# A change to a kernel

A Trainium2 kernel in raw Bass. Each change is traced through the code before it is run; then its result is given, and at the end why.

## The inputs

The reference program's inputs, by name, type and shape:

~~~text
L0_attn_x: float32 [16, 256, 128]
L0_attn_W_in: float32 [384, 128]
L0_attn_W_out: float32 [128, 128]
L0_ffn_W1: float32 [8, 128, 512]
L0_ffn_b1: float32 [8, 512]
L0_ffn_W2: float32 [8, 512, 128]
L0_ffn_b2: float32 [8, 128]
L0_ffn_Wr: float32 [128, 8]
L0_ffn_br: float32 [8]
L1_attn_norm_w: float32 [128]
L1_attn_in_w: float32 [256, 128]
L1_attn_in_b: float32 [256]
L1_attn_gate_w: float32 [256, 128]
L1_attn_gate_b: float32 [256]
L1_attn_b_w: float32 [256, 256]
L1_attn_b_b: float32 [256]
L1_attn_c_w: float32 [256, 256]
L1_attn_c_b: float32 [256]
L1_attn_d_w: float32 [256, 256]
L1_attn_d_b: float32 [256]
L1_attn_out_w: float32 [128, 256]
L1_attn_out_b: float32 [128]
L1_attn_a_log: float32 [256]
L1_ffn_Wq: float32 [128, 2560]
L1_ffn_Wkv: float32 [128, 5120]
L1_ffn_Ws: float32 [128, 40]
L1_ffn_Wd: float32 [128, 40]
L1_ffn_Wo: float32 [64, 640]
L2_attn_wq: float32 [128, 64]
L2_attn_wk: float32 [128, 64]
L2_attn_wv: float32 [128, 64]
L2_attn_fcq_w: float32 [64, 1024]
L2_attn_fcq_b: float32 [1024]
L2_attn_fck_w: float32 [64, 1024]
L2_attn_fck_b: float32 [1024]
L2_attn_fcv_w: float32 [64, 1024]
L2_attn_fcv_b: float32 [1024]
L2_attn_fco_w: float32 [1024, 128]
L2_attn_fco_b: float32 [128]
L2_ffn_Wg: float32 [128, 8]
L2_ffn_W1: float32 [8, 128, 256]
L2_ffn_b1: float32 [8, 256]
L2_ffn_W2: float32 [8, 256, 128]
L2_ffn_b2: float32 [8, 128]
L3_attn_Wq: float32 [128, 128]
L3_attn_Wk: float32 [128, 128]
L3_attn_Wv: float32 [128, 128]
L3_attn_Wb: float32 [4, 128]
L3_attn_conv_q: float32 [128, 4]
L3_attn_conv_k: float32 [128, 4]
L3_attn_conv_v: float32 [128, 4]
L3_attn_fir_s: float32 [4, 32, 3]
L3_attn_fir_m: float32 [4, 32, 15]
L3_attn_fir_l: float32 [4, 32, 63]
L3_attn_gate_w: float32 [4, 5, 128]
L3_attn_gate_b: float32 [4, 5]
L3_attn_log_temp: float32 [4, 1]
L3_attn_eps_param: float32 [4, 1]
L3_attn_norm_w: float32 [32]
L3_attn_Wo: float32 [128, 128]
L3_ffn_Wg: float32 [128, 8]
L3_ffn_W_in: float32 [8, 128, 512]
L3_ffn_W_out: float32 [8, 256, 128]
~~~

## The kernel

This version passes the check below. Parts that the changes do not touch are left out, as marked.

~~~python
import numpy as np
import concourse.bass as bass
from concourse import mybir
from contextlib import ExitStack
F32 = mybir.dt.float32
ALU = mybir.AluOpType
ACT = mybir.ActivationFunctionType
AX = mybir.AxisListType
P = 128
BATCH, SEQ = 16, 256
TOKENS = BATCH * SEQ
GW = 512
GROUPS = TOKENS // GW
BPG = GW // SEQ
TPG = GW // P
TILES = TOKENS // P
EXPERTS = 8
HOP = 150.0
TABLES = {"Exp": 1, "Ln": 2, "Gelu": 3, "Silu": 4, "Sigmoid": 5}
expected = {}
def due(after):
    return max([expected.get((id(s), v), 0.0) for s, v in flat(after)], default=0.0)
def width(ap):
    return int(np.prod(ap.shape[1:]))
class Engine:
    latest = 0.0
    def __init__(self, name, ctx, nc):
        self.name, self.ctx, self.nc = name, ctx, nc
        self.queue, self.seen = [], {}
        self.sem, self.count = None, 0
        self.clock = 0.0
    def phase(self, label):
        self.sem = self.ctx.enter_context(self.nc.semaphore(f"{self.name}_{label}"))
        self.count = 0
    def wait(self, after):
        self.clock = max(self.clock, due(after) + HOP)
        for token in flat(after):
            sem, value = token
            if self.seen.get(id(sem), 0) < value:
                self.seen[id(sem)] = value
                self.queue.append(lambda eng, s=sem, v=value: eng.wait_ge(s, v))
    def run(self, emit, after=(), signal=True, cost=100.0):
        self.wait(after)
        self.clock += cost
        if not signal:
            self.queue.append(emit)
            return None
        self.count += 1
        sem = self.sem
        self.queue.append(lambda eng: emit(eng).then_inc(sem, 1))
        expected[(id(sem), self.count)] = self.clock
        Engine.latest = max(Engine.latest, self.clock)
        return (sem, self.count)
    def play(self, eng):
        for item in self.queue:
            item(eng)
def flat(after):
    if after is None:
        return []
    if isinstance(after, tuple) and len(after) == 2 and isinstance(after[1], int):
        return [after]
    return [t for a in after for t in flat(a)]
class Slot:
    def __init__(self, tensor, index):
        self.tensor, self.index, self.after = tensor, index, []
    def __getitem__(self, key):
        return self.tensor[key]
class Pool:
    def __init__(self, slots):
        self.free = list(slots)
        self.slots = len(self.free)
    def take(self):
        assert self.free, ("no buffer is free here", self.slots)
        best = min(range(len(self.free)), key=lambda n: due(self.free[n].after))
        return self.free.pop(best)
    def put(self, slot, readers):
        slot.after = flat(readers)
        self.free.append(slot)
class Lane:
    def __init__(self, pieces):
        self.pieces, self.current, self.ready = list(pieces), None, 0.0
    def may_step(self):
        return self.current is not None or (len(self.pieces) > 0 and self.pieces[0][0]())
    def step(self):
        if self.current is None:
            self.current = self.pieces.pop(0)[1]()
        Engine.latest = 0.0
        needs = next(self.current, "end")
        self.ready = due(needs) if needs not in (None, "end") else Engine.latest
        if needs == "end":
            self.current = None
    def over(self):
        return self.current is None and not self.pieces
def run_lanes(k, *lanes):
    while not all(lane.over() for lane in lanes):
        able = [lane for lane in lanes if lane.may_step()]
        assert able, "no lane may go on"
        now = k.T.clock
        ready = [lane for lane in able if lane.ready <= now]
        (ready[0] if ready else min(able, key=lambda lane: lane.ready)).step()
def staged(units, *stages):
    last = max(lag for lag, _ in stages)
    for n in range(len(units) + last):
        for lag, f in reversed(stages):
            if 0 <= n - lag < len(units):
                f(units[n - lag])
        yield [units[n + 1 - lag]["t"] for lag, _ in stages if 0 <= n + 1 - lag < len(units) and "t" in units[n + 1 - lag]]
class Kernel:
    def __init__(self, nc, ins, out):
        self.nc, self.ins, self.out = nc, ins, out
        self.ctx = ExitStack()
        self.V = Engine("vector", self.ctx, nc)
        self.A = Engine("scalar", self.ctx, nc)
        self.G = Engine("gpsimd", self.ctx, nc)
        self.T = Engine("tensor", self.ctx, nc)
        self.D = Engine("sync", self.ctx, nc)
        self.stores = []
        self.table = 0
    def sb(self, name, shape, dt=F32):
        return self.ctx.enter_context(self.nc.sbuf_tensor(name, shape, dt))
    def phase(self, label):
        for e in (self.V, self.A, self.G, self.T):
            e.phase(label)
    def load(self, name, pairs, after=()):
        sem = self.ctx.enter_context(self.nc.semaphore(f"load_{name}"))
        self.D.wait(after)
        for dst, src in pairs:
            self.D.queue.append(lambda eng, d=dst, s=src: eng.dma_start(d, s).then_inc(sem, 16))
        return (sem, 16 * len(pairs))
    def mm(self, products, after=(), start=True, stop=True):
        self.T.wait(after)
        token = None
        n = len(products)
        for i, (o, l, r) in enumerate(products):
            token = self.T.run(lambda eng, o=o, l=l, r=r, a=(start and i == 0), z=(stop and i == n - 1):
                               eng.matmul(o, l, r, start=a, stop=z, skip_group_check=True),
                               signal=(i == n - 1), cost=width(o) * 4 / 2.4)
        return token
    def mms(self, products, after=()):
        self.T.wait(after)
        token = None
        for i, (o, l, r) in enumerate(products):
            token = self.T.run(lambda eng, o=o, l=l, r=r: eng.matmul(o, l, r, start=True, stop=True,
                                                                     skip_group_check=True),
                               signal=(i == len(products) - 1), cost=width(o) * 4 / 2.4)
        return token
    def turn(self, pairs, after=()):
        self.T.wait(after)
        token = None
        for i, (o, a) in enumerate(pairs):
            k = a.shape[0]
            token = self.T.run(lambda eng, o=o, a=a, k=k: eng.transpose(o, a, self.ident[0:k, 0:k]),
                               signal=(i == len(pairs) - 1), cost=width(o) * 2 / 2.4)
        return token
    def tt(self, out, a, b, op, after=(), on=None):
        return (on or self.V).run(lambda eng: eng.tensor_tensor(out, a, b, op), after,
                                  cost=(70 + 2.1 * width(out) if on is self.G else 70 + 1.05 * width(out)))
    def ts(self, out, a, s1, s2, op0, op1=None, after=(), on=None):
        if op1 is None:
            return (on or self.V).run(lambda eng: eng.tensor_scalar(out, a, s1, None, op0), after, cost=70 + 0.7 * width(out))
        return (on or self.V).run(lambda eng: eng.tensor_scalar(out, a, s1, s2, op0, op1), after, cost=70 + 0.7 * width(out))
    def recip(self, out, a, after=()):
        return self.V.run(lambda eng: eng.reciprocal(out, a), after, cost=70 + 6.3 * width(out))
    def stt(self, out, a, s, b, op0, op1, after=()):
        return self.V.run(lambda eng: eng.scalar_tensor_tensor(out=out, in0=a, scalar=s, in1=b, op0=op0, op1=op1), after, cost=70 + 1.05 * width(out))
    def red(self, out, a, op, after=(), negate=False):
        return self.V.run(lambda eng: eng.tensor_reduce(out, a, AX.X, op, negate=negate), after, cost=70 + 1.05 * width(a))
    def scan(self, out, decay, add, after=()):
        return self.V.run(lambda eng: eng.tensor_tensor_scan(out, decay, add, 0.0, ALU.mult, ALU.add), after, cost=70 + 2.1 * width(out))
    def act(self, out, a, func, bias=None, scale=1.0, accum=None, after=()):
        def emit(eng):
            kw = {"scale": scale}
            if bias is not None:
                kw["bias"] = bias
            if accum is not None:
                kw["accum_out"] = accum
            return eng.activation(out, a, func, **kw)
        table = TABLES.get(func.name, self.table)
        switch, self.table = (0.0 if table == self.table else 1300.0), table
        return self.A.run(emit, after, cost=switch + 180 + (100 if accum is not None else 0) + 0.83 * width(out))
    def vcopy(self, out, a, after=(), on=None):
        return (on or self.V).run(lambda eng: eng.tensor_copy(out, a), after, cost=70 + 1.05 * width(out))
    def acopy(self, out, a, after=(), scale=1.0):
        return self.act(out, a, ACT.Copy, scale=scale, after=after)
    def fill(self, out, value, after=(), on=None):
        return (on or self.G).run(lambda eng: eng.memset(out, value), after)
    def keep_where(self, ap, pattern, base, mult, op, fill, after=()):
        return self.G.run(lambda eng: eng.affine_select(out=ap, in_=ap, compare_op=op, fill=fill, base=base,
                                                        pattern=pattern, channel_multiplier=mult), after)
    def setup(self):
        self.xT = self.sb("x_channels", [P, TOKENS])
        self.xn = self.sb("normed_channels", [P, TOKENS])
        self.ident = self.sb("identity", [P, P])
        self.mean_w = self.sb("mean_weights", [P, P])
        self.eps = self.sb("eps_columns", [P, 4])
        self.scratch = Pool([Slot(self.sb(f"scratch{i}", [P, GW]), i) for i in range(SCRATCH)])
        self.banks = Pool([Slot(self.ctx.enter_context(self.nc.psum_tensor(f"bank{i}", [P, GW], F32)), i)
                           for i in range(8)])
        self.gate_slots = Pool([Slot(self.sb(f"gate_tile{i}", [P, GW]), i) for i in range(GATE_SLOTS)])
        for slot in self.gate_slots.free:
            slot.sem, slot.landed = self.ctx.enter_context(self.nc.semaphore(f"gate_tile{slot.index}")), 0
        self.stats = Pool([Slot(self.sb(f"stats{i}", [P, 16]), i) for i in range(12)])
        self.phase("setup")
        t = [self.fill(self.ident[:, :], 0.0),
             self.fill(self.mean_w[:, :], 1.0 / P)]
        for i, e in enumerate((1e-5, 1e-6, 0.0, 1.0)):
            t.append(self.fill(self.eps[:, i:i + 1], e))
        a = self.keep_where(self.ident[:, :], [[-1, P]], 0, 1, ALU.not_equal, 1.0, after=t)
        self.const = [a, t]
        for e in (self.V, self.A, self.T):
            e.wait(self.const)
        self.x_ready = [self.load(f"x{g}", [(self.cols(self.xT, g), self.ins["x"][:, g * GW:(g + 1) * GW])])
                        for g in range(GROUPS)]
        self.xn_ready = [None] * GROUPS
        self.t_acc = [None] * GROUPS
        self.xn_read = [[] for _ in range(GROUPS)]
    def cols(self, t, g):
        return t[:, g * GW:(g + 1) * GW]
    def layernorm(self, g):
        x, xn = self.cols(self.xT, g), self.cols(self.xn, g)
        mean, sq, var = self.banks.take(), self.scratch.take(), self.banks.take()
        t_mean = self.mm([(mean[:, :], self.mean_w[:, :], x)], after=[mean.after, self.x_ready[g]])
        yield
        t_d = self.tt(xn, x, mean[:, :], ALU.subtract, after=[t_mean, self.xn_read[g]])
        yield
        self.banks.put(mean, t_d)
        t_sq = self.act(sq[:, :], xn, ACT.Square, after=[t_d, sq.after])
        yield
        t_var = self.mm([(var[:, :], self.mean_w[:, :], sq[:, :])], after=[t_sq, var.after])
        yield
        t_r = self.inverse_root(sq[:, :], var, self.eps[:, 0:1], t_var)
        yield
        self.xn_ready[g] = self.tt(xn, xn, sq[:, :], ALU.mult, after=[t_r, t_d])
        self.scratch.put(sq, self.xn_ready[g])
        self.xn_read[g] = []
        yield
    def inverse_root(self, out, bank, eps, after):
        t = self.act(out, bank[:, :], ACT.Ln, bias=eps, after=after)
        self.banks.put(bank, t)
        return self.act(out, out, ACT.Exp, scale=-0.5, after=t)
    def first_layernorm(self):
        if self.first_layer:
            for g in range(0, GROUPS, 4):
                run_lanes(self, *[Lane([(lambda: True, lambda h=h: self.layernorm(h))]) for h in range(g, g + 4)])
    def one_hot_first(self, mask, score, tmp, col, weight, n, w, after):
        v3 = lambda a: a.rearrange("p (n w) -> p n w", w=w)
        b = lambda c: c.unsqueeze(2).to_broadcast([P, n, w])
        t = self.red(col, v3(score), ALU.max, after=after)
        t = self.tt(v3(tmp), v3(score), b(col), ALU.is_equal, after=t)
        t = self.tt(tmp, tmp, weight, ALU.mult, after=t)
        t = self.red(col, v3(tmp), ALU.max, after=t)
        t = self.tt(v3(mask), v3(tmp), b(col), ALU.is_equal, after=t)
        return t
    def softmax_experts(self, name, Wr, after, bias=None):
        N = TILES * EXPERTS
        bank = self.banks.take()
        t = self.mms([(bank[:, i * EXPERTS:(i + 1) * EXPERTS], self.xn[:, i * P:(i + 1) * P], Wr)
                      for i in range(TILES)], after=[bank.after, after, self.xn_ready])
        v3 = lambda a: a.rearrange("p (n w) -> p n w", w=EXPERTS)
        bc = lambda c: c.unsqueeze(2).to_broadcast([P, TILES, EXPERTS])
        lg, pr, col = self.scratch.take(), self.scratch.take(), self.scratch.take()
        l, p, c = lg[:, 0:N], pr[:, 0:N], col[:, 0:TILES]
        if bias is None:
            t = self.vcopy(l, bank[:, 0:N], after=[t, lg.after])
        else:
            t = self.tt(v3(l), v3(bank[:, 0:N]), bias.unsqueeze(1).to_broadcast([P, TILES, EXPERTS]), ALU.add,
                        after=[t, lg.after])
        self.banks.put(bank, t)
        t = self.red(c, v3(l), ALU.max, after=[t, col.after])
        t = self.tt(v3(l), v3(l), bc(c), ALU.subtract, after=t)
        t_e = self.act(p, l, ACT.Exp, after=[t, pr.after])
        t = self.red(c, v3(p), ALU.add, after=[t_e, t])
        t = self.recip(c, c, after=t)
        t = self.tt(v3(p), v3(p), bc(c), ALU.mult, after=t)
        self.scratch.put(col, t)
        return lg, pr, t
    def gates_to_rows(self, gates, label, after):
        rows = self.nc.dram_tensor(f"gate_rows_{label}", (EXPERTS, TOKENS), F32).ap()
        sem = self.ctx.enter_context(self.nc.semaphore(f"gate_rows_{label}"))
        for g in range(GROUPS):
            bank, gt = self.banks.take(), self.scratch.take()
            t = self.turn([(bank[0:EXPERTS, i * P:(i + 1) * P],
                            gates[:, (TPG * g + i) * EXPERTS:(TPG * g + i + 1) * EXPERTS]) for i in range(TPG)],
                          after=[bank.after, after])
            t = self.vcopy(gt[0:EXPERTS, :], bank[0:EXPERTS, :], after=[t, gt.after])
            self.banks.put(bank, t)
            self.D.wait(t)
            self.D.queue.append(lambda eng, g=g, gt=gt: eng.dma_start(rows[:, g * GW:(g + 1) * GW], gt[0:EXPERTS, :])
                                .then_inc(sem, 16))
            self.scratch.put(gt, (sem, 16 * GROUPS))
        self.stores.append((sem, 16 * GROUPS))
        return rows, (sem, 16 * GROUPS)
    def gate_tile(self, rows, t_rows, e, g):
        slot = self.gate_slots.take()
        slot.landed += 16
        self.D.wait([t_rows, slot.after])
        src = rows[e:e + 1, g * GW:(g + 1) * GW].broadcast_to([P, GW])
        self.D.queue.append(lambda eng: eng.dma_start(slot[:, :], src).then_inc(slot.sem, 16))
        slot.token = (slot.sem, slot.landed)
        return slot
    def experts(self, g, rows, acc, nf, hidden, gated, W2, b2, after, ahead=4):
        x = self.cols(self.xn, g)
        units = [{"e": e, "f": f} for e in range(EXPERTS) for f in range(nf)]
        gates, used = {}, {e: [] for e in range(EXPERTS)}
        def fetch(u):
            if u["f"] == 0:
                gates[u["e"]] = self.gate_tile(*rows, u["e"], g)
        def up(u):
            u.update(hidden(u["e"], u["f"], x))
        def times_gate(u):
            e = u["e"]
            u["t"] = gated(u, gates[e])
            used[e].append(u["t"])
            if u["f"] == nf - 1:
                self.gate_slots.put(gates[e], used[e])
        def down(u):
            n = u["e"] * nf + u["f"]
            tok = self.mm([(acc[:, :], W2(u["e"], u["f"]), u["slot"][:, :])], after=[u["t"]] + ([acc.after] if n == 0 else []),
                          start=(n == 0), stop=(n == len(units) - 1 and b2 is None))
            self.scratch.put(u["slot"], tok)
            self.t_acc[g] = tok
        yield from staged(units, (0, fetch), (ahead, up), (ahead + 1, times_gate), (ahead + 4, down))
        if b2 is not None:
            gt = self.gate_slots.take()
            gt.landed += 16
            self.D.wait(gt.after)
            self.D.queue.append(lambda eng: eng.dma_start(gt[0:EXPERTS, :], rows[0][:, g * GW:(g + 1) * GW]).then_inc(gt.sem, 16))
            self.t_acc[g] = self.mm([(acc[:, :], b2, gt[0:EXPERTS, :])], after=[(gt.sem, gt.landed), after], start=False)
            self.gate_slots.put(gt, self.t_acc[g])
    def gate_and_add(self, g, acc, t_acc, s, silu=None):
        x = self.cols(self.xT, g)
        if silu is None:
            sl = self.scratch.take()
            t = self.act(sl[:, :], acc[:, :], ACT.Silu, after=[t_acc, sl.after])
            self.banks.put(acc, t)
        else:
            sl, t = silu, t_acc
        t = self.tt(sl[:, :], sl[:, :], s[:, :], ALU.mult, after=[t, s.token])
        self.scratch.put(s, t)
        self.x_ready[g] = self.tt(x, x, sl[:, :], ALU.add, after=t)
        self.scratch.put(sl, self.x_ready[g])
        self.xn_read[g] = [t_acc, s.token]
        if self.last_layer:
            self.D.wait(self.x_ready[g])
            sem = self.ctx.enter_context(self.nc.semaphore(f"store_group{g}"))
            self.D.queue.append(lambda eng: eng.dma_start(self.out[:, g * GW:(g + 1) * GW], x).then_inc(sem, 16))
            self.stores.append((sem, 16))
        else:
            yield
            yield from self.layernorm(g)
    def banks_readers(self):
        return [s.after for s in self.banks.free + self.scratch.free + self.stats.free]
    def finish(self):
        self.D.wait(self.stores)
        with self.nc.Block() as block:
            block.sync(self.D.play)
            block.vector(self.V.play)
            block.scalar(self.A.play)
            block.gpsimd(self.G.play)
            block.tensor(self.T.play)
        self.ctx.close()
LAYERS = [3]
SCRATCH = 38
REGION_WORDS = (10300, 12200)
GATE_SLOTS = 4
L0_HEADS = 16
L0_DH = P // L0_HEADS
L0_ORDERS = (1, 2, 3, 4, 5)
L0_FF = 4
def chebyshev_weights():
    order = 6
    alpha = (np.arange(order, dtype=np.float32) + 1.0) ** (-1.5)
    tail = np.flip(np.cumsum(np.flip(alpha)))
    beta = np.concatenate([np.zeros(1, np.float32), tail[1:].astype(np.float32), np.zeros(order - 1, np.float32)])
    return beta / beta.sum()
def layer0(k, region):
    nc, ins = k.nc, k.ins
    beta = chebyshev_weights()
    assert [i for i in range(len(beta)) if beta[i] != 0] == list(L0_ORDERS)
    k.phase("L0")
    take = region.take
    W1 = take("p (e f) -> p e f", e=EXPERTS, f=512)
    W2 = take("p (e c d) -> p e c d", e=EXPERTS, c=L0_FF, d=P)
    b1 = take("p (n) -> p n", n=EXPERTS * L0_FF)
    b2 = take("p (n) -> p n", n=P)[0:EXPERTS, :]
    Wr = take("p (n) -> p n", n=EXPERTS)
    br = take("p (n) -> p n", n=EXPERTS)
    Win = take("p (n) -> p n", n=3 * P)
    Wout = take("p (n) -> p n", n=P)
    NO = len(L0_ORDERS)
    rows = NO * L0_HEADS
    head_sum = take("p (o r) -> p o r", o=NO, r=rows)
    head_back = take("p (n) -> p n", n=P)[0:rows, :]
    ones = take("p (n) -> p n", n=SEQ)
    gates = take("p (n) -> p n", n=TILES * EXPERTS)
    weight = take("p (n w) -> p n w", n=TILES, w=EXPERTS)
    small = k.load("L0_small", [(Wr, ins["L0_Wr"][:, :]), (br, ins["L0_br"][:, :].broadcast_to([P, EXPERTS])),
                                (Win, ins["L0_Win"][:, :]), (Wout, ins["L0_Wout"][:, :]), (b1, ins["L0_b1"][:, :]),
                                (b2, ins["L0_b2"][:, :])], after=region.free_after)
    big = k.load("L0_experts", [(W1[:, e, :], ins["L0_W1"][e, :, :]) for e in range(EXPERTS)] +
                 [(W2[:, e, :, :], ins["L0_W2"][e, :, :].rearrange("(c p) d -> p c d", p=P)) for e in range(EXPERTS)])
    t = [k.fill(head_sum, 0.0, after=region.free_after), k.fill(ones, 1.0)]
    const = [t[1]]
    for o in range(NO):
        v = head_sum[:, o, o * L0_HEADS:(o + 1) * L0_HEADS]
        t1 = k.fill(v, 1.0, after=t)
        t2 = k.keep_where(v, [[-L0_DH, L0_HEADS]], 0, 1, ALU.is_ge, 0.0, after=t1)
        const.append(k.keep_where(v, [[L0_DH, L0_HEADS]], L0_DH - 1, -1, ALU.is_ge, 0.0, after=t2))
    hb = head_back.rearrange("p (h d) -> p h d", d=L0_DH)
    bank, buf = k.banks.take(), k.scratch.take()
    t0 = k.ts(buf[:, 0:rows], head_sum[:, 0, :], float(beta[L0_ORDERS[0]]), None, ALU.mult, after=[const, buf.after])
    for o in range(1, NO):
        t0 = k.stt(buf[:, 0:rows], head_sum[:, o, :], float(beta[L0_ORDERS[o]]), buf[:, 0:rows], ALU.mult, ALU.add, after=t0)
    t0 = k.turn([(bank[0:rows, 0:P], buf[:, 0:rows])], after=[bank.after, t0])
    t0 = k.vcopy(head_back, bank[0:rows, 0:P], after=t0)
    k.banks.put(bank, t0)
    k.scratch.put(buf, t0)
    for e in range(EXPERTS):
        const.append(k.fill(weight[:, :, e:e + 1], float(EXPERTS - e)))
    const.append(t0)
    k.T.wait(const)
    k.V.wait(const)
    k.first_layernorm()
    W = TILES * EXPERTS
    lg, pr, t_p = k.softmax_experts("L0", Wr, small, bias=br)
    tmp, col = k.scratch.take(), k.scratch.take()
    t = k.one_hot_first(gates, lg[:, 0:W], tmp[:, 0:W], col[:, 0:TILES], weight.rearrange("p n w -> p (n w)"),
                        TILES, EXPERTS, after=[t_p, tmp.after, col.after])
    t_gates = k.tt(gates, gates, pr[:, 0:W], ALU.mult, after=[t, t_p])
    for s in (lg, pr, tmp, col):
        k.scratch.put(s, t_gates)
    gate_rows = k.gates_to_rows(gates, "L0", t_gates)
    def attention(g):
        x = k.cols(k.xn, g)
        k.T.wait(small)
        xs = []
        for i in range(2):
            b, s = k.banks.take(), k.scratch.take()
            t = k.mm([(b[:, :], Win[:, i * P:(i + 1) * P], x)], after=[b.after, k.xn_ready[g]])
            yield
            t = k.act(s[:, :], b[:, :], ACT.Copy, scale=float(1.0 / np.sqrt(np.float32(L0_DH))), after=[t, s.after])
            yield
            k.banks.put(b, t)
            t = k.ts(s[:, :], s[:, :], -1.0 + 1e-6, 1.0 - 1e-6, ALU.max, ALU.min, after=t)
            xs.append((s, t))
            yield
        b, v = k.banks.take(), k.scratch.take()
        t = k.mm([(b[:, :], Win[:, 2 * P:3 * P], x)], after=b.after)
        yield
        t_v = k.acopy(v[:, :], b[:, :], after=[t, v.after])
        k.banks.put(b, t_v)
        yield
        prev, cur, dbl = [None, None], [xs[0], xs[1]], []
        for s, t in xs:
            d = k.scratch.take()
            dbl.append((d, k.ts(d[:, :], s[:, :], 2.0, None, ALU.mult, after=[t, d.after])))
        num = k.scratch.take()
        sums = [k.banks.take(), k.banks.take()]
        t_num = None
        t_sum = [None, None]
        for o in range(NO):
            if o > 0:
                for i in range(2):
                    n = k.scratch.take()
                    (cs, ct), (ds, dt) = cur[i], dbl[i]
                    t = k.tt(n[:, :], ds[:, :], cs[:, :], ALU.mult, after=[ct, dt, n.after])
                    if prev[i] is None:
                        t = k.ts(n[:, :], n[:, :], -1.0, None, ALU.add, after=t)
                    else:
                        ps, pt = prev[i]
                        t = k.tt(n[:, :], n[:, :], ps[:, :], ALU.subtract, after=[t, pt], on=k.G)
                        k.scratch.put(ps, [t, t_sum[i], t_num])
                    prev[i], cur[i] = cur[i], (n, t)
            for i in range(2):
                s, t = cur[i]
                t_sum[i] = k.mm([(sums[i][0:rows, :], head_sum[:, o, :], s[:, :])],
                                after=[t] + ([sums[i].after] if o == 0 else []), start=(o == 0), stop=(o == NO - 1))
            yield
            kv, cu = k.scratch.take(), k.scratch.take()
            t = k.tt(kv[:, :], cur[1][0][:, :], v[:, :], ALU.mult, after=[cur[1][1], t_v, kv.after])
            t_c = [k.scan(cu[:, j * SEQ:(j + 1) * SEQ], ones, kv[:, j * SEQ:(j + 1) * SEQ], after=[t, cu.after])
                   for j in range(BPG)]
            dst = num if o == 0 else kv
            t = k.stt(dst[:, :], cur[0][0][:, :], float(beta[L0_ORDERS[o]]), cu[:, :], ALU.mult, ALU.mult,
                      after=[t_c, cur[0][1]] + ([num.after] if o == 0 else []))
            t_q = t
            if o > 0:
                t = k.tt(num[:, :], num[:, :], kv[:, :], ALU.add, after=[t, t_num], on=k.G)
            k.scratch.put(kv, t)
            k.scratch.put(cu, t_q)
            t_num = t
            yield
        for i in range(2):
            for s in (prev[i][0], cur[i][0], dbl[i][0]):
                k.scratch.put(s, [t_num, t_sum[i]])
        k.scratch.put(v, t_num)
        kc, den = k.scratch.take(), k.banks.take()
        t_c = [k.scan(kc[0:rows, j * SEQ:(j + 1) * SEQ], ones[0:rows, :], sums[1][0:rows, j * SEQ:(j + 1) * SEQ],
                      after=[t_sum[1], kc.after]) for j in range(BPG)]
        t = k.tt(kc[0:rows, :], kc[0:rows, :], sums[0][0:rows, :], ALU.mult, after=[t_c, t_sum[0]])
        k.banks.put(sums[0], t)
        k.banks.put(sums[1], t)
        yield
        t = k.mm([(den[:, :], head_back, kc[0:rows, :])], after=[t, den.after])
        yield
        t = k.ts(kc[:, :], den[:, :], 1e-7, None, ALU.add, after=t)
        k.banks.put(den, t)
        t = k.recip(kc[:, :], kc[:, :], after=t)
        t = k.tt(num[:, :], num[:, :], kc[:, :], ALU.mult, after=[t, t_num])
        k.scratch.put(kc, t)
        yield
        b, s = k.banks.take(), k.scratch.take()
        t = k.mm([(b[:, :], Wout, num[:, :])], after=[t, b.after])
        yield
        s.token = k.acopy(s[:, :], b[:, :], after=[t, s.after])
        k.scratch.put(num, t)
        k.banks.put(b, s.token)
        k.mixed[g] = s
        yield
    def ffn(g):
        k.T.wait([big, small])
        acc = k.banks.take()
        def hidden(e, f, x):
            b, s = k.banks.take(), k.scratch.take()
            t = k.mm([(b[:, :], W1[:, e, f * P:(f + 1) * P], x)], after=b.after)
            n = e * L0_FF + f
            t = k.act(s[:, :], b[:, :], ACT.Gelu, bias=b1[:, n:n + 1], after=[t, s.after, small])
            k.banks.put(b, t)
            return {"slot": s, "t": t}
        def gated(u, gate):
            s = u["slot"]
            return k.tt(s[:, :], s[:, :], gate[:, :], ALU.mult, after=[u["t"], gate.token])
# ... lines 533 to 536 left out
def run_layer(k, mix, ffn):
    k.mixed = [None] * GROUPS
    passed = []
    def experts(g):
        yield from ffn(g)
        passed.append(g)
    run_lanes(k, Lane([(lambda g=g: len(passed) >= g - 1, lambda g=g: mix(g)) for g in range(GROUPS)]),
              Lane([(lambda g=g: k.mixed[g] is not None, lambda g=g: experts(g)) for g in range(GROUPS)]))
class Region:
    def __init__(self, tensor, words, free_after):
        self.tensor, self.words, self.free_after, self.at = tensor, words, free_after, 0
    def take(self, pattern, **sizes):
        n = int(np.prod(list(sizes.values())))
        n += -n % 8
        assert self.at + n <= self.words, ("region", self.at + n)
        ap = self.tensor[:, self.at:self.at + int(np.prod(list(sizes.values())))]
        self.at += n
        return ap if len(sizes) == 1 else ap.rearrange(pattern, **sizes)
L1_INNER = 2
L1_H, L1_E, L1_DH, L1_K = 8, 5, 64, 3
L1_ROW = L1_H * L1_DH
def top_mask(k, mask, score, tmp, pick, col, weight, n, w, count, after):
    t = after
    for r in range(count):
        t = k.one_hot_first(pick, score, tmp, col, weight, n, w, after=t)
        if r == 0:
            t_m = k.vcopy(mask, pick, after=t)
        else:
            t_m = k.tt(mask, mask, pick, ALU.add, after=[t, t_m])
        if r < count - 1:
            t = k.stt(score, pick, -4.0, score, ALU.mult, ALU.add, after=t)
        t = [t, t_m]
    return t
def scores(k, u, q, kk, after):
    u["S"], u["max"] = k.banks.take(), k.stats.take()
    bank, mx = u["S"], u["max"]
    t = k.mms([(bank[:, i * SEQ:(i + 1) * SEQ], q[:, i * P:(i + 1) * P], kk) for i in range(2)],
              after=[bank.after, after])
    u["t"] = k.red(mx[:, 0:2], bank[:, :].rearrange("p (i j) -> p i j", j=SEQ), ALU.max, after=[t, mx.after], negate=True)
def exponentials(k, u, rsum, after):
    bank, mx, p = u["S"], u["max"], k.scratch.take()
    u["t"] = [k.act(p[:, i * SEQ:(i + 1) * SEQ], bank[:, i * SEQ:(i + 1) * SEQ], ACT.Exp, bias=mx[:, i:i + 1],
                    accum=rsum[:, i:i + 1], after=[u["t"], p.after, after]) for i in range(2)]
    k.banks.put(bank, u["t"])
    k.stats.put(mx, u["t"])
    u["p"] = p
def turned_scores(k, p, t_p, on_vector):
    bank, pt = k.banks.take(), k.scratch.take()
    t = k.turn([(bank[:, jc * SEQ + i * P:jc * SEQ + (i + 1) * P], p[:, i * SEQ + jc * P:i * SEQ + (jc + 1) * P])
                for jc in range(2) for i in range(2)], after=[bank.after, t_p])
    k.scratch.put(p, t)
    copy = k.vcopy if on_vector else k.acopy
    t = copy(pt[:, :], bank[:, :], after=[t, pt.after])
    k.banks.put(bank, t)
    return pt, t
def layer1(k, region):
# ... lines 593 to 605 left out
    NR = TPG * 2 * L1_H
# ... lines 607 to 686 left out
    W = 2 * L1_H * L1_E
    NW = TPG * W
    heads = lambda a: a.rearrange("p (h d) -> p h d", d=L1_DH)
    routed, projected, gated_out, passed = {}, {}, {}, []
    def per_head(s, i, which, e):
        v = s[:, 0:NW].rearrange("p (n w h e) -> p n w h e", n=TPG, w=2, h=L1_H, e=L1_E)
        return v[:, i, which, :, e].unsqueeze(2).to_broadcast([P, L1_H, L1_DH])
# ... lines 694 to 717 left out
        def product(u):
            i, kind, which, e = u["i"], u["kind"], u["which"], u["e"]
            bank, dst = k.banks.take(), k.scratch.take()
            t = k.mm([(bank[:, :], x[:, i * P:(i + 1) * P], Wx[kind][:, e, :])], after=bank.after)
            t = k.tt(heads(dst[:, :]), heads(bank[:, :]), per_head(sg, i, which, e), ALU.mult, after=[t, t_g, dst.after])
            k.banks.put(bank, t)
            u["dst"], u["t"] = dst, t
        def add(u):
            i, kind, e, dst, t = u["i"], u["kind"], u["e"], u["dst"], u["t"]
            if e == 0:
                u["all"]["sum"] = (dst, t)
            else:
                acc, t_acc = u["all"]["sum"]
                t = k.tt(acc[:, :], acc[:, :], dst[:, :], ALU.add, after=[t, t_acc], on=k.G)
                k.scratch.put(dst, t)
                u["all"]["sum"] = (acc, t)
            if kind == "v" and e == L1_E - 1:
                vs.append(u["all"]["sum"])
# ... lines 736 to 758 left out
    def attend(bt):
# ... lines 760 to 762 left out
        O = [k.banks.take(), k.banks.take()]
# ... lines 764 to 766 left out
        def query_key(u):
            h = u["h"]
            m, r = h // 2, (h % 2) * L1_DH
            q, kk = [turned[n][m // 2][r:r + L1_DH, (m % 2) * SEQ:(m % 2 + 1) * SEQ] for n in ("q", "k")]
            scores(k, u, q, kk, [t_turned["q"], t_turned["k"]])
        def exps(u):
            exponentials(k, u, rsv[:, u["h"], :], rs.after)
            u["sums"] = u["t"]
        def turn(u):
            u["pt"], u["t"] = turned_scores(k, u["p"], u["t"], u["h"] % 4 == 0)
        def times_v(u):
            h, pt = u["h"], u["pt"]
            for i in range(2):
                t = k.mm([(O[i][:, h * L1_DH:(h + 1) * L1_DH], pt[:, jc * SEQ + i * P:jc * SEQ + (i + 1) * P],
                           vs[jc][0][:, h * L1_DH:(h + 1) * L1_DH]) for jc in range(2)],
                         after=[u["t"], vs[0][1], vs[1][1], O[i].after])
            k.scratch.put(pt, t)
            done.append(t)
# ... lines 785 to 793 left out
        for i in range(2):
# ... lines 795 to 808 left out
            k.scratch.put(o, t)
            bank, at = k.banks.take(), k.scratch.take()
            pieces = ((0, P), (1, P), (2, L1_E * L1_DH - 2 * P))
            t = k.turn([(bank[0:w, c * P:(c + 1) * P], mixd[:, c * P:c * P + w]) for c, w in pieces], after=[ts, bank.after])
            k.scratch.put(mixd, t)
            t_c = [k.acopy(at[:, 0:2 * P], bank[:, 0:2 * P], after=[t, at.after]),
                   k.acopy(at[0:64, 2 * P:3 * P], bank[0:64, 2 * P:3 * P], after=t)]
            k.banks.put(bank, t_c)
            yield
            bank = k.banks.take()
            t = k.mm([(bank[:, 0:P], Wo[0:w, c, :], at[0:w, c * P:(c + 1) * P]) for c, w in pieces], after=[t_c, bank.after])
            k.scratch.put(at, t)
            t = k.acopy(fo[:, n * P:(n + 1) * P], bank[:, 0:P], after=[t, fo.after])
            k.banks.put(bank, t)
# ... lines 823 to 825 left out
        if b == BPG - 1:
# ... lines 827 to 831 left out
            passed.append(g)
    k.mixed = [None] * GROUPS
    attended = []
    def attend_and_count(bt):
        yield from attend(bt)
        attended.append(bt)
    run_lanes(k, Lane([(lambda g=g: len(passed) >= g - 1, lambda g=g: recurrence(g)) for g in range(GROUPS)]),
              Lane([(lambda bt=bt: bt in projected and k.mixed[bt // BPG] is not None, lambda bt=bt: attend_and_count(bt))
                    for bt in range(BATCH)]),
              Lane([(lambda bt=bt: len(attended) >= bt - 1, lambda bt=bt: project(bt)) for bt in range(BATCH)]))
    return k.x_ready
def layouts1(a):
    T = lambda n: a[n].T
# ... lines 845 to 847 left out
    H, E, DH = L1_H, L1_E, L1_DH
# ... lines 849 to 858 left out
def top2_gates(k, gates, pr, t_p, weight, spare, both=None):
    W = TILES * EXPERTS
# ... lines 861 to 874 left out
def layer2(k, region):
# ... lines 876 to 912 left out
    def attention(g):
# ... lines 914 to 948 left out
        def exps(u):
            u["sums"] = k.stats.take()
            exponentials(k, u, u["sums"][:, 0:2], u["sums"].after)
        def normalise(u):
            rs, p, t_e = u["sums"], u["p"], u["t"]
            t_r = k.recip(rs[:, 0:2], rs[:, 0:2], after=t_e)
            u["t"] = [k.ts(p[:, i * SEQ:(i + 1) * SEQ], p[:, i * SEQ:(i + 1) * SEQ], rs[:, i:i + 1], None, ALU.mult,
                           after=[t_r, t_e]) for i in range(2)]
            k.stats.put(rs, u["t"])
        def turn(u):
            u["pt"], u["t"] = turned_scores(k, u["p"], u["t"], (2 * u["m"] + u["half"]) % 2 == 0)
        def times_v(u):
# ... lines 961 to 963 left out
            O = pairs[m]["O"]
# ... lines 965 to 977 left out
        def fold(u):
            m = u["m"]
            if u["b"] == BPG - 1 and u["half"] == 1:
                state["t"] = k.mm([(acc[:, :], Fo[:, m, :], pairs[m]["s"][:, :])],
                                  after=[pairs[m]["t"]] + ([acc.after] if m == 0 else []),
                                  start=(m == 0), stop=(m == L2_PAIRS - 1))
                k.scratch.put(pairs[m]["s"], state["t"])
# ... lines 985 to 998 left out
        def hidden(e, f, x):
            b, s = k.banks.take(), k.scratch.take()
            t = k.mm([(b[:, :], W1[:, e, f * P:(f + 1) * P], x)], after=b.after)
            n = e * L2_FF + f
            t = k.act(s[:, :], b[:, :], ACT.Relu, bias=b1[:, n:n + 1], after=[t, s.after, big])
            k.banks.put(b, t)
            return {"slot": s, "t": t}
        def gated(u, gate):
            s = u["slot"]
            return k.tt(s[:, :], s[:, :], gate[:, :], ALU.mult, after=[u["t"], gate.token])
# ... lines 1009 to 1012 left out
def layouts2(a):
    return {"L2_Wqk": np.concatenate([a["L2_attn_wq"], a["L2_attn_wk"]], axis=1), "L2_Wv": a["L2_attn_wv"],
            "L2_Fqk": np.concatenate([a["L2_attn_fcq_w"], a["L2_attn_fck_w"]], axis=0), "L2_Fv": a["L2_attn_fcv_w"],
            "L2_Fv_b": a["L2_attn_fcv_b"].reshape(1, -1), "L2_Fo": a["L2_attn_fco_w"],
            "L2_cols": np.concatenate([columns(a["L2_attn_" + n]) for n in ("fcq_b", "fck_b", "fco_b")], axis=1),
            "L2_Wg": a["L2_ffn_Wg"], "L2_W1": a["L2_ffn_W1"], "L2_W2": a["L2_ffn_W2"],
            "L2_b1": columns(a["L2_ffn_b1"]), "L2_b2": a["L2_ffn_b2"]}
# ... lines 1020 to 1031 left out
def l3_constants():
    r, c = np.arange(P)[:, None], np.arange(P)[None, :]
    same = r // L3_CHUNK == c // L3_CHUNK
    masks = [(r >> (n + 1) == c >> (n + 1)) & ((r >> n) % 2 == 0) & ((c >> n) % 2 == 1) for n in range(L3_LEVELS)]
    masks.append(same & (r <= c))
    masks.append(same)
    masks.append(r < c)
    path = np.zeros((P, L3_PATHS, P), np.float32)
    for h in range(L3_H):
        for p in range(L3_PATHS):
            path[h * L3_PATHS + p, p, h * L3_D:(h + 1) * L3_D] = 1.0
    return np.concatenate([np.concatenate(masks, axis=1).astype(np.float32), path.reshape(P, -1)], axis=1)
def layer3(k, region, filters):
# ... lines 1045 to 1051 left out
    GW_ = take("p (n) -> p n", n=L3_H * L3_PATHS)
# ... lines 1053 to 1065 left out
    NP = L3_H * L3_PATHS
# ... lines 1067 to 1076 left out
    const.append(k.fill(all_ones, 1.0, after=free))
    const.append(k.ts(head_mean, head_block, 1.0 / L3_D, None, ALU.mult, after=[loaded, free]))
    const.append(k.vcopy(Wbx, Wb.unsqueeze(2).to_broadcast([P, L3_H, L3_D]), after=[loaded, free]))
# ... lines 1080 to 1085 left out
    CP, VP = L3_CONV - 1, L3_LMAX - 1
# ... lines 1087 to 1089 left out
        s.after = flat([k.fill(s[:, :, 0:CP], 0.0, after=filters.free_after), filters.free_after])
    for s in vpads.free:
        s.after = flat([k.fill(s[:, :, 0:VP], 0.0, after=filters.free_after), filters.free_after])
# ... lines 1093 to 1101 left out
    HT = 16
    for half in range(TILES // HT):
# ... lines 1104 to 1107 left out
        pr = probs[:, half * n:(half + 1) * n]
        rows = pr.rearrange("p (n w) -> p n w", w=L3_PATHS)
        c = cl[:, 0:HT * L3_H]
        bc = c.unsqueeze(2).to_broadcast([P, HT * L3_H, L3_PATHS])
# ... lines 1112 to 1115 left out
        def per_head(v, op, t):
            toks = []
            for h in range(L3_H):
                a = by_tile[:, :, h * L3_PATHS:(h + 1) * L3_PATHS]
                toks.append(k.ts(a, a, v[:, h:h + 1], None, op, after=t))
            return toks
        t = per_head(inv_t, ALU.mult, t)
        t = k.red(c, rows, ALU.max, after=[t, cl.after])
        t = k.tt(rows, rows, bc, ALU.subtract, after=t)
        t_e = k.act(pr, pr, ACT.Exp, after=t)
        t = k.red(c, rows, ALU.add, after=[t_e, t])
        t = k.recip(c, c, after=t)
        t = k.tt(rows, rows, bc, ALU.mult, after=t)
        k.scratch.put(cl, t)
        t = per_head(keep, ALU.mult, t)
        t_probs = per_head(eps, ALU.add, t)
    k.scratch.put(rs, t_probs)
    W = TILES * EXPERTS
# ... lines 1134 to 1187 left out
    def prepare(g):
        x = k.cols(k.xn, g)
        rows = []
        for n in range(3):
            b, pad, s = k.banks.take(), pads.take(), k.scratch.take()
# ... lines 1193 to 1203 left out
            if n < 2:
                t = k.act(s[:, :], s[:, :], ACT.Silu, after=t)
                rows.append((s, t))
            else:
                v = vpads.take()
# ... lines 1209 to 1212 left out
            yield
        (q, t_q), (kk, t_k) = rows
        t_q = yield from unit_rows(q, t_q, k.eps[:, 1:2], head_block)
        yield
# ... lines 1217 to 1310 left out
    def path_rows(g):
        b, pt = k.banks.take(), k.scratch.take()
        t = k.turn([(b[0:NP, i * P:(i + 1) * P], probs[:, (TPG * g + i) * NP:(TPG * g + i + 1) * NP]) for i in range(TPG)],
                   after=[b.after, t_probs])
        t_pt = k.acopy(pt[0:NP, :], b[0:NP, :], after=[t, pt.after])
        k.banks.put(b, t_pt)
        return pt, t_pt
# ... lines 1318 to 1323 left out
        def add_path(p, value, t_value):
            b = k.banks.take()
            t = k.mm([(b[:, :], path[:, p, :], pt[0:NP, :])], after=[t_pt, b.after])
            dst = o if state["t"] is None else k.scratch.take()
            t = k.tt(batches(dst[:, :]), batches(b[:, :]), value, ALU.mult, after=[t, t_value, dst.after])
            k.banks.put(b, t)
            used = t
            if dst is not o:
                t = k.tt(o[:, :], o[:, :], dst[:, :], ALU.add, after=[t, state["t"]], on=k.G)
                k.scratch.put(dst, t)
            state["t"] = t
            return used
# ... lines 1336 to 1365 left out
        k.scratch.put(pt, t)
        filtered[g] = (o, state["t"])
    values, filtered = {}, {}
    def recur(g):
        d = prepared.pop(g)
        (q, t_q), (kk, t_k), (k_nat, t_kn), (u, t_u), (w, t_w) = d["q"], d["k"], d["k_nat"], d["u"], d["w"]
        S = [k.scratch.take(), k.scratch.take()]
        t_S = k.fill(S[0][:, 0:BPG * P], 0.0, after=S[0].after)
        t_read = [[], S[1].after]
        s_bank, o_bank, w_bank = k.banks.take(), k.banks.take(), k.banks.take()
        t_o = []
        t_wread = w_bank.after
        for c in range(L3_CHUNKS):
            cur, nxt = S[c % 2], S[(c + 1) % 2]
            ci, tl = c % L3_CPT, c // L3_CPT
            r = slice(ci * L3_CHUNK, (ci + 1) * L3_CHUNK)
            at = lambda b: (TPG // BPG * b + tl) * P + ci * L3_CHUNK
            rd = []
            if c > 0:
                t = k.mms([(w_bank[r, b * P:(b + 1) * P], w[:, at(b):at(b) + L3_CHUNK], cur[:, b * P:(b + 1) * P])
                           for b in range(BPG)], after=[t_S, t_w, t_wread])
                yield
                rd.append(t)
                uu = tiles(u[:, :])[r, tl::TPG // BPG, :]
                t_u = [t_u, k.tt(uu, uu, w_bank[r, 0:BPG * P].rearrange("p (b n) -> p b n", b=BPG), ALU.subtract, after=[t, t_u])]
                t_wread = t_u[1]
            t = k.mms([(o_bank[:, at(b):at(b) + L3_CHUNK], cur[:, b * P:(b + 1) * P], q[:, at(b):at(b) + L3_CHUNK])
                       for b in range(BPG)], after=[t_S, t_q, o_bank.after])
            rd.append(t)
            t_o.append(t)
            t_read[c % 2] = rd
            yield
            if c < L3_CHUNKS - 1:
                for b in range(BPG):
                    col = (TPG // BPG * b + tl) * P
                    t = k.mm([(s_bank[:, b * P:(b + 1) * P], k_nat[r, col:col + P], u[r, col:col + P])],
                             after=[t_u, t_kn, s_bank.after], start=(c == 0 and b == 0), stop=(c == L3_CHUNKS - 2))
                t_S = k.tt(nxt[:, 0:BPG * P].rearrange("p (b n) -> p b n", b=BPG),
                           s_bank[:, 0:BPG * P].rearrange("p (b n) -> p b n", b=BPG),
                           head_block.unsqueeze(1).to_broadcast([P, BPG, P]), ALU.mult, after=[t, t_read[(c + 1) % 2]])
                k.T.wait(t_S)
                yield
        k.banks.put(s_bank, t_S)
        k.banks.put(w_bank, t_wread)
        for s in S:
            k.scratch.put(s, t_read)
        k.scratch.put(w, t_read)
        k.scratch.put(k_nat, t_S)
        b, dl = k.banks.take(), k.scratch.take()
        t_i = []
        def chunk_scores(h):
            r = slice(h["h"] * L3_D, (h["h"] + 1) * L3_D)
            bs, s = k.banks.take(), k.scratch.take()
            t = k.mms([(bs[:, i * P:(i + 1) * P], kk[r, i * P:(i + 1) * P], q[r, i * P:(i + 1) * P]) for i in range(TPG)],
                      after=[t_k, t_q, bs.after])
            h["read"] = t
            h["s"], h["t"] = s, k.tt(tiles(s[:, :]), tiles(bs[:, :]), four(causal), ALU.mult, after=[t, s.after])
            k.banks.put(bs, h["t"])
        def times_u(h):
            n, s = h["h"], h["s"]
            t_i.append(k.mms([(b[n * L3_D:(n + 1) * L3_D, i * P:(i + 1) * P], u[:, i * P + n * L3_D:i * P + (n + 1) * L3_D],
                               s[:, i * P:(i + 1) * P]) for i in range(TPG)], after=[t_u, h["t"], b.after]))
            k.scratch.put(s, t_i[-1])
        heads = [{"h": h} for h in range(L3_H)]
        yield from staged(heads, (0, chunk_scores), (1, times_u))
        k.scratch.put(q, [t_read, heads[-1]["read"]])
        k.scratch.put(kk, heads[-1]["read"])
        k.scratch.put(u, t_i)
        t = k.acopy(dl[:, :], o_bank[:, :], after=[t_o, dl.after])
        yield
        k.banks.put(o_bank, t)
        t_dl = k.tt(dl[:, :], dl[:, :], b[:, :], ALU.add, after=[t, t_i])
        k.banks.put(b, t_dl)
        yield
        pt, t_pt = path_rows(g)
        yield
        o, filtered_t = filtered.pop(g)
        b = k.banks.take()
        t = k.mm([(b[:, :], path[:, 3, :], pt[0:NP, :])], after=[t_pt, b.after])
        yield
        t = k.tt(dl[:, :], dl[:, :], b[:, :], ALU.mult, after=[t, t_dl])
        k.banks.put(b, t)
        k.scratch.put(pt, t)
        t = k.tt(o[:, :], o[:, :], dl[:, :], ALU.add, after=[t, filtered_t])
        k.scratch.put(dl, t)
        t = yield from unit_rows(o, t, k.eps[:, 0:1], head_mean, norm_w)
        yield
        b, s = k.banks.take(), k.scratch.take()
        t = k.mm([(b[:, :], Wo, o[:, :])], after=[t, b.after])
        yield
        s.token = k.acopy(s[:, :], b[:, :], after=[t, s.after])
        k.scratch.put(o, t)
        k.banks.put(b, s.token)
        k.mixed[g] = s
        yield
    def ffn(g):
        k.T.wait(big)
        acc = k.banks.take()
        def hidden(e, f, x):
            ba, bg, s = k.banks.take(), k.banks.take(), k.scratch.take()
            t = k.mm([(ba[:, :], W1[:, e, f * P:(f + 1) * P], x)], after=ba.after)
            t_g = k.mm([(bg[:, :], W1[:, e, (L3_FF + f) * P:(L3_FF + f + 1) * P], x)], after=bg.after)
            t = k.act(s[:, :], ba[:, :], ACT.Gelu, after=[t, s.after])
            k.banks.put(ba, t)
            return {"slot": s, "t": [t, t_g], "bg": bg}
        def gated(u, gate):
            s, bg = u["slot"], u["bg"]
            t = k.tt(s[:, :], s[:, :], bg[:, :], ALU.mult, after=u["t"])
            k.banks.put(bg, t)
            return k.tt(s[:, :], s[:, :], gate[:, :], ALU.mult, after=[t, gate.token])
        yield from k.experts(g, gate_rows, acc, L3_FF, hidden, gated, lambda e, f: W2[:, e, f, :], None, after=[])
        yield from k.gate_and_add(g, acc, k.t_acc[g], k.mixed[g])
    k.mixed = [None] * GROUPS
    mixed, passed = [], []
    def recur_and_count(g):
        yield from recur(g)
        mixed.append(g)
    def ffn_and_count(g):
        yield from ffn(g)
        passed.append(g)
    run_lanes(k, Lane([(lambda g=g: g in prepared and g in filtered, lambda g=g: recur_and_count(g)) for g in range(GROUPS)]),
              Lane([(lambda g=g: len(mixed) >= g - 1 and len(passed) >= g - 2, lambda g=g: prepare(g)) for g in range(GROUPS)]),
              Lane([(lambda g=g: g in values, lambda g=g: filters_of(g)) for g in range(GROUPS)]),
              Lane([(lambda g=g: k.mixed[g] is not None, lambda g=g: ffn_and_count(g)) for g in range(GROUPS)]))
    return k.x_ready
def layouts3(a):
    g = lambda n: a["L3_attn_" + n]
    return {"L3_Wqkv": np.concatenate([g("Wq").T, g("Wk").T, g("Wv").T], axis=1), "L3_Wo": g("Wo").T, "L3_Wb": g("Wb").T,
            "L3_taps": np.concatenate([g("conv_q"), g("conv_k"), g("conv_v")] +
                                      [g("fir_" + n).reshape(P, -1) for n in "sml"] +
                                      [np.tile(g("norm_w"), L3_H).reshape(P, 1)], axis=1),
            "L3_gate_w": g("gate_w").reshape(L3_H * L3_PATHS, P).T,
            "L3_row": np.concatenate([g(n).reshape(1, -1) for n in ("gate_b", "log_temp", "eps_param")], axis=1),
            "L3_consts": l3_constants(), "L3_Wg": a["L3_ffn_Wg"], "L3_W1": a["L3_ffn_W_in"], "L3_W2": a["L3_ffn_W_out"]}
def columns(v):
    return v.reshape(-1, P).T
def layouts(a):
    d = {"x": a["L0_attn_x"].reshape(TOKENS, P).T}
    if 0 in LAYERS:
        d.update({
            "L0_W1": a["L0_ffn_W1"], "L0_W2": a["L0_ffn_W2"], "L0_b1": columns(a["L0_ffn_b1"]), "L0_b2": a["L0_ffn_b2"],
            "L0_Wr": a["L0_ffn_Wr"], "L0_br": a["L0_ffn_br"].reshape(1, EXPERTS),
            "L0_Win": a["L0_attn_W_in"].T, "L0_Wout": a["L0_attn_W_out"].T})
    if 1 in LAYERS:
        d.update(layouts1(a))
    if 2 in LAYERS:
        d.update(layouts2(a))
    if 3 in LAYERS:
        d.update(layouts3(a))
    return d
def build(nc, ins, out, layers=LAYERS):
    k = Kernel(nc, ins, out)
    k.setup()
    words = REGION_WORDS
    regions = [k.sb("weights_even", [P, words[0]]), k.sb("weights_odd", [P, words[1]])]
    free = [[], []]
    for n in layers:
        k.first_layer, k.last_layer = n == layers[0], n == layers[-1]
        own, other = [Region(regions[m], words[m], free[m]) for m in (n % 2, 1 - n % 2)]
        done = layer3(k, own, other) if n == 3 else (layer0, layer1, layer2)[n](k, own)
        print("REGION", n, own.at, other.at)
        free[n % 2] = [done, k.banks_readers()]
    k.finish()
def kernel(**inputs):
    import concourse.bacc as bacc
    from concourse.bass_utils import run_bass_kernel_spmd
    arrays = {name: np.ascontiguousarray(a) for name, a in layouts({n: np.asarray(a) for n, a in inputs.items()}).items()}
    nc = bacc.Bacc("TRN2", target_bir_lowering=False, num_devices=1)
    ins = {name: nc.dram_tensor(f"in_{name}", a.shape, mybir.dt.from_np(a.dtype), kind="ExternalInput").ap()
           for name, a in arrays.items()}
    out = nc.dram_tensor("out_x", (P, TOKENS), F32, kind="ExternalOutput").ap()
    build(nc, ins, out)
    r = run_bass_kernel_spmd(nc, [{f"in_{name}": a for name, a in arrays.items()}], core_ids=[0])
    return np.ascontiguousarray(r.results[0]["out_x"].T).reshape(BATCH, SEQ, P)
~~~

## The check

Each version is built for the chip and then run in the instruction-level simulator with its race detector on. The run must end, and the outputs must be finite and agree with the reference within bounds. A version can fail by a data race, a semaphore race, a deadlock, NaN or inf, wrong values, a read of memory that it has not written, or a refusal by the build. The simulator fills memory that was never written with NaN and refuses most reads of bytes that still belong to an earlier tile.

## Change 1, to the kernel above

~~~diff
--- before.py
+++ after.py
@@ -277,6 +277,8 @@
     def gates_to_rows(self, gates, label, after):
         rows = self.nc.dram_tensor(f"gate_rows_{label}", (EXPERTS, TOKENS), F32).ap()
         sem = self.ctx.enter_context(self.nc.semaphore(f"gate_rows_{label}"))
+        stored = (sem, 16 * GROUPS)
+        staging = []
         for g in range(GROUPS):
             bank, gt = self.banks.take(), self.scratch.take()
             t = self.turn([(bank[0:EXPERTS, i * P:(i + 1) * P],
@@ -287,9 +289,12 @@
             self.D.wait(t)
             self.D.queue.append(lambda eng, g=g, gt=gt: eng.dma_start(rows[:, g * GW:(g + 1) * GW], gt[0:EXPERTS, :])
                                 .then_inc(sem, 16))
-            self.scratch.put(gt, (sem, 16 * GROUPS))
-        self.stores.append((sem, 16 * GROUPS))
-        return rows, (sem, 16 * GROUPS)
+            staging.append(gt)
+        for gt in staging:
+            self.scratch.put(gt, stored)
+        expected[(id(sem), stored[1])] = self.V.clock + 2500.0
+        self.stores.append(stored)
+        return rows, stored
     def gate_tile(self, rows, t_rows, e, g):
         slot = self.gate_slots.take()
         slot.landed += 16
@@ -359,7 +364,7 @@
             block.gpsimd(self.G.play)
             block.tensor(self.T.play)
         self.ctx.close()
-LAYERS = [3]
+LAYERS = [0,1,2,3]
 SCRATCH = 38
 REGION_WORDS = (10300, 12200)
 GATE_SLOTS = 4
@@ -1523,7 +1528,6 @@
         k.first_layer, k.last_layer = n == layers[0], n == layers[-1]
         own, other = [Region(regions[m], words[m], free[m]) for m in (n % 2, 1 - n % 2)]
         done = layer3(k, own, other) if n == 3 else (layer0, layer1, layer2)[n](k, own)
-        print("REGION", n, own.at, other.at)
         free[n % 2] = [done, k.banks_readers()]
     k.finish()
 def kernel(**inputs):
~~~

### Trace

1. The diff, in order.
- Hunk 1, `gates_to_rows`: names the token `stored = (sem, 16 * GROUPS)`, value 128, and adds an empty list `staging`.
- Hunk 2, same function: `scratch.put` leaves the loop. Eight `gt` slots are collected, then put with `stored`. An `expected` entry of `self.V.clock + 2500.0` is added. The return value is the same pair.
- Hunk 3: `LAYERS` goes from `[3]` to `[0,1,2,3]`.
- Hunk 4: a `print` goes away.

2. `gates_to_rows`, first trip, g=0. `bank, gt = self.banks.take(), self.scratch.take()`; four transposes write `bank[0:8, 0:512]`; `vcopy` writes `gt[0:8, :]` after `[t, gt.after]`; the sync queue gets a wait on the copy and one DMA that adds 16. Trip g=4 takes a fifth slot, and trip g=7 an eighth. The semaphore then stands at 8 × 16 = 128, equal to `stored[1]`. Each put follows all eight takes.

3. Question: could a slot be taken again inside the loop and make a cycle? With the old put, a token absent from `expected` gave `due` 0.0, so `take` could choose that slot for trip g+1. Its `vcopy` would then wait for 128 while the later DMAs waited for that copy. In the new loop a staged slot is not in `free`, so no trip can take it. All eight DMAs are already in the sync queue before anybody can wait on `stored`, and each waits only on a copy issued earlier.

4. Question: is the shared semaphore sound with eight DMAs in flight? The Trainium skill, on DMA semaphores, warns that an intermediate value does not say which DMA landed when several share one semaphore. The only value waited for is 128, the total of every increment, so no partial count can meet it. `gate_tile` does `self.D.wait([t_rows, slot.after])`, so the DRAM rows are complete before they are read. The name carries the label, which is "L0" in the printed call, so that call has its own semaphore.

5. Bank reuse in that loop: `self.banks.put(bank, t)` carries the copy's token and the next `turn` waits on `bank.after`. The transposes of g+1 cannot meet the VectorE read of g in one bank.

6. The new `expected` entry. It is used by `due`, which feeds `Engine.wait`'s modelled clock, lane readiness and slot choice. The emitted wait still comes from the token itself. A poor 2500 estimate alters order and choice only; reuse still waits on `s.after`. The staged slots stay readable by DMA until 128, and a later writer includes `slot.after`.

7. Scratch demand in layer 0. Before `gates_to_rows`, `for s in (lg, pr, tmp, col): k.scratch.put(s, t_gates)` returns everything, and `buf` was put earlier, so 38 are free and 8 are taken. In attention the live set is 2 `xs`, `v`, 2 `dbl`, `num`, up to 4 in `prev`/`cur`, one new `n`, `kv` and `cu`: about 13. The experts lane holds about 5, `mixed` up to 2 or 3, and layernorm 1. That is well under 38. Banks: 2 `sums`, one more, `acc`, a hidden bank put at once, and 2 in layernorm stay below 8.

8. Layer 0 region, words: 4096 + 4096 + 32 + 128 + 8 + 8 + 384 + 128 + 400 + 128 + 256 + 256 + 256 = 10176, under 10300; every term is a multiple of 8. The partly hidden layers 1 and 2 cannot be summed.

9. SBUF, bytes per partition: `xT` and `xn` 32768, identity and mean weights 1024, eps 16, scratch 38 × 2048 = 77824, gate tiles 8192, stats 768, regions 22500 × 4 = 90000. The sum is 210592 against about 212,800 usable. None of these depends on `LAYERS`. Any further allocation in hidden layer lines is unknown.

10. Region hand-over, new with four layers. `free[n % 2] = [done, k.banks_readers()]`, where `done` is the list `k.x_ready` itself, mutated later. Question: could a late flattening name tokens of the layer then running? `k.load(..., after=region.free_after)` flattens at the call, and the pads of layer 3 use `flat([... filters.free_after])` in setup. At layer 2's start the list holds layer 1's results, which follow layer 0's. A mutated list therefore names later work than needed, already issued. At layer 3's start `other` is the even region with layer 2's readers. That orders the overwrite.

11. Layer 0's `big` load has no `after` of its own. The sync queue already holds the wait from `small`, and for the first layer the list is empty.

12. Cross-layer data. With `last_layer` false, `gate_and_add` runs `yield from self.layernorm(g)`, which writes `xn` after `[t_mean, self.xn_read[g]]`, holding `t_acc` and `s.token`. In layer 0 `t_acc` follows the last down product of that group, behind all `up` products reading `xn`; `s.token` follows the mixer's chain. Layer 1 starts with `first_layer` false, and its left-out lines likely wait on `xn_ready` before reading `xn`. Nothing reads `xn` unwritten.

13. Layer 0 recurrence, o=1, o=2 and o=4. At o=1 `prev` is None and `n = 2·x·x − 1`. At o=2 GpSimd subtracts `ps` in place after VectorE's product token, and `ps` goes back with `[t, t_sum[i], t_num]`; `t_num` from o=1 follows the `kv` and `stt` reads. At o=4 the same tokens move on. All GpSimd operands are SBUF, as the Trainium skill's PSUM rule requires. `sums[i]` start at o=0 and stop at o=4 in two separate banks, so neither first product clears the other's bits.

14. Layer 1's `O` banks: each `mm` starts and stops one head's 64 columns before the next head. The Trainium skill says a first product clears bits over the bank, not data, so finished heads keep their values. Lines in `attend` and the routing code are left out; nothing is inferred from them.

15. Weighing. The deferred put removes a possible cycle and creates no unordered access. The riskiest new access is the reuse of a staging slot after its DMA, closed by `self.scratch.put(gt, stored)` at the full count of 128. The widened layer list rests partly on hidden code, where a pool assertion or region overflow would be the likeliest trouble. The printed lines point to a pass.

Verdict before the run: it passes the check (chance of passing: 77 in 100).

### Result

The version passed the check.

## Why change 1 passed

A near version deadlocked:

~~~text
DeadlockException: Deadlock detected!
simulate(): machine quiescent with 27 timeline(s) still parked — deadlock:
  core 0 I-13362: parked on SemWait { wait: SyncWait { sync_type: semaphore, id: 135, ant_name: Some("gate_rows_L2"), wait_mode: sem_ge_imm, wait_value: Some(128), wait_reg: None }, receive_overhead_ns: 8 }
  core 0 I-17834: parked on SemWait { wait: SyncWait { sync_type: semaphore, id: 129, ant_name: Some("vector_L2"), wait_mode: sem_ge_imm, wait_value: Some(264), wait_reg: None }, receive_overhead_ns: 8 }
[cut]
~~~

From that version to this one:

~~~diff
--- before.py
+++ after.py
@@ -278,4 +278,6 @@
         rows = self.nc.dram_tensor(f"gate_rows_{label}", (EXPERTS, TOKENS), F32).ap()
         sem = self.ctx.enter_context(self.nc.semaphore(f"gate_rows_{label}"))
+        stored = (sem, 16 * GROUPS)
+        staging = []
         for g in range(GROUPS):
             bank, gt = self.banks.take(), self.scratch.take()
@@ -288,7 +290,10 @@
             self.D.queue.append(lambda eng, g=g, gt=gt: eng.dma_start(rows[:, g * GW:(g + 1) * GW], gt[0:EXPERTS, :])
                                 .then_inc(sem, 16))
-            self.scratch.put(gt, (sem, 16 * GROUPS))
-        self.stores.append((sem, 16 * GROUPS))
-        return rows, (sem, 16 * GROUPS)
+            staging.append(gt)
+        for gt in staging:
+            self.scratch.put(gt, stored)
+        expected[(id(sem), stored[1])] = self.V.clock + 2500.0
+        self.stores.append(stored)
+        return rows, stored
     def gate_tile(self, rows, t_rows, e, g):
         slot = self.gate_slots.take()
~~~

The fragile place is the choice of `gt` in `gates_to_rows`. `take` picks the free slot with the least `due`, and `due` gives 0.0 to a token absent from `expected`.

In the near version `self.scratch.put(gt, (sem, 16 * GROUPS))` stood inside the loop. By layer 2 the other free slots likely carried positive times, so the slot just put back won. The next `vcopy` then waited through `gt.after` for 128. The DMA feeding that count waited on that same copy in `self.D.wait(t)`, so the count could not reach 128.

The message fits: one instruction is parked on `gate_rows_L2` with `wait_value: Some(128)`, likely that copy. The wait on `vector_L2` for 264 is likely downstream; the engines are not named.

Here `staging.append(gt)` holds the slots back, and `put` runs after all eight DMAs are queued. No trip can take a staged slot, and every later wait for 128 has its eight increments issued ahead. The `expected` entry alters modelled time and, through it, slot choice and lane order; it does not alter the count that a token waits for.

With `LAYERS = [3]` the old lines likely survived because never-used slots, also at 0.0, stood earlier in the free list and `min` keeps the first. The rule comes from the code; the message confirms the hang.

The trace in hindsight. The forecast was right. Step 3 decided it: it gave the 0.0 estimate, the cycle and the deferred put, which the near run confirms.

Step 7 is false in "about 13": the `xs` slots are already those in `prev` and `cur`, and the new `n` never coexists with `kv` and `cu`. The most is 10: two `prev`, two `cur`, two `dbl`, `v`, `num`, `kv`, `cu`. The margin below 38 only grows.

The sums 10176 and 210592 recount correctly. Step 10 took `done` as `k.x_ready` for layers 0 and 2, whose return lines are left out; step 12 assumed layer 1's wait on `xn_ready`. The pass settles the doubts on hidden pool, region and space use for this check; a chip run is not run.

To carry over. When a loop puts a buffer back with a token that only the whole loop's increments can reach, check whether a later trip can take that buffer, including how the allocator ranks a token it has no estimate for.
